# A change to a kernel

A Trainium2 kernel in raw Bass. Each change is traced through the code before it is run; then its result is given, and at the end why.

## The inputs

From the reference program:

~~~python
kernel_name = 'mk_flamingo_gated_d1_seqx_r8_75d11d'
~~~

The reference program's inputs, by name, type and shape:

~~~text
x: float32 [4, 512, 128]
ctx_1024: float32 [4, 77, 128]
mask_BxS2_bk0: bool [4, 77]
g_xattn: float32 [1]
g_ffn: float32 [1]
L0_xattn_W_Q: float32 [128, 128]
L0_xattn_b_Q: float32 [128]
L0_xattn_W_K: float32 [128, 128]
L0_xattn_b_K: float32 [128]
L0_xattn_W_V: float32 [128, 128]
L0_xattn_b_V: float32 [128]
L0_xattn_W_O: float32 [128, 128]
L0_xattn_b_O: float32 [128]
L0_ffn_Wr: float32 [128, 8]
L0_ffn_Wg: float32 [8, 128, 64]
L0_ffn_Wu: float32 [8, 128, 64]
L0_ffn_Wd: float32 [8, 64, 128]
L0_ffn_Sg: float32 [128, 128]
L0_ffn_Su: float32 [128, 128]
L0_ffn_Sd: float32 [128, 128]
L0_ffn_expert_bias: float32 [8]
~~~

## The kernel

This version passes the check below. Parts that the changes do not touch are left out, as marked.

~~~python
from contextlib import ExitStack
import concourse.bass as bass
from concourse import mybir
F32 = mybir.dt.float32
F32R = mybir.dt.float32r
U8 = mybir.dt.uint8
ALU = mybir.AluOpType
ACT = mybir.ActivationFunctionType
AX = mybir.AxisListType
P = 128
B = 4
S = 512
D = 128
NT = S // P
H = 16
DH = D // H
LK = 77
G = 4
HG = H // G
GR = HG * DH
TERMS = 3
KR = TERMS * GR
MR = 2 * HG
GK = HG * LK
HALF = 2 * GK
NC = 5
CH = 2 * NC
GS = 436
E = 8
FE = 64
EC = E * FE // P
FC = EC + 1
EPS = 1e-5
QB = 3
PR = 4
HR = 4
LAG = 2
CHUNKS = CH * B
FFN = FC * B
MAX_RUN = [2, 2, 2, 2, 2, 1, 1]
MAXJ = [(0, 6), (6, 12), (12, 16)]
def chunk_rows(c):
    return min(P, HALF - P * c)
def kx_parts(half, c):
    parts = []
    if P * c < GK:
        parts.append((2 * half, 2 * half * GS + P * c))
    if P * c + chunk_rows(c) > GK:
        parts.append((2 * half + 1, 2 * half * GS + P + P * c))
    return parts
STEP = {
    "ln1_stats": [None, None, 0, 6], "ln1_apply": [None, None, 1, 8],
    "t1": [None, None, 2, 12], "xnt": [None, None, 1, 12], "q": [None, None, 3, 14],
    "qh": [None, None, 2, 12], "ql": [None, None, 4, 14],
    "k": [None, None, 4, 14], "kx": [None, None, 4, 14], "vr": [1, 5, 8, 16], "den": [None, None, None, 16],
    "mx": [None, 0, 9, 20], "split_max": [None, 6, 16, 26], "mt": [None, 7, 17, 27],
    "inverse0": [9, 16, 25, 37], "normalise0": [10, 18, 27, 39], "inverse1": [12, 22, 31, None], "normalise1": [14, 24, 33, None],
    "last_normalise": [41, 42],
    "project": [15, 24, 34, 47], "residual": [15, 25, 35, 47], "ln2": [17, 27, 36, 48], "t2": [18, 28, 39, 49],
    "x2h": [17, 27, 38, 49], "x2l": [18, 28, 39, 49], "logits": [19, 29, 41, 50], "sum": [19, 30, 41, 49], "first_pick": [20, 31, 44, 49], "pick": [22, 32, 45, 50],
    "weights": [24, 34, 46, 52], "rt": [27, 35, 48, 54],
    "wo": [0], "bo": [1], "bias": [6],
}
def due(stage, step):
    return [b for b, at in enumerate(STEP[stage]) if at == step]
def max_due(step):
    return [(b, n) for b in range(B) if STEP["mx"][b] is not None and 0 <= step - STEP["mx"][b] < len(MAX_RUN)
            for n in range(sum(MAX_RUN[:step - STEP["mx"][b]]), sum(MAX_RUN[:step - STEP["mx"][b] + 1]))]
def repeats_due(step):
    return [(b, i) for b in range(B) for i in range(2) if STEP["vr"][b] + i == step]
def drain_order():
    order = [("k", 0), ("k", 1)] + [("mx", 0, n) for n in range(3 * NT)] + [("mt", 0)]
    for step in range(CHUNKS + FFN):
        if step >= CHUNKS:
            order.append(("up", step - CHUNKS))
        order += [("mx", b, n) for b, n in max_due(step)]
        for stage in ("mt", "k"):
            order += [(stage, b) for b in due(stage, step)]
        order += [("vr", b, i) for b, i in repeats_due(step)]
        order += [("rt", b) for b in due("rt", step)]
    return order
DRAIN = {use: n for n, use in enumerate(drain_order())}
def ffn_chunk(n):
    b, k = n // FC, n % FC
    return b, (k - 1) % FC if b < B - 1 else k
def build(nc, x, ctx, mask, mask_t, g_att, g_ffn, w_q, b_q, b_qx, w_k, b_k, w_v, b_v, w_o, b_o,
          w_r, w_g, w_u, w_d, s_g, s_u, s_d, e_bias, out):
    with ExitStack() as stack:
        def sb(name, shape, dt=F32):
            return stack.enter_context(nc.sbuf_tensor(name, shape, dt))
        def ps(name):
            return stack.enter_context(nc.psum_tensor(name, [P, 512], F32))
        def sem(name):
            return stack.enter_context(nc.semaphore(name))
        X = sb("X", [P, B, NT, D])
        XR = sb("XR", [P, B, NT, D])
        CTX = sb("CTX", [LK, B, D])
        MASK8 = sb("MASK8", [LK, B, LK], U8); MASKT = sb("MASKT", [LK, B], U8)
        WQ = sb("WQ", [D, D]); WK = sb("WK", [D, D]); WV = sb("WV", [D, D]); WO = sb("WO", [D, D])
        BQ = sb("BQ", [D, 1]); BV = sb("BV", [D, 1]); BO = sb("BO", [P, D])
        BK = sb("BK", [KR, G]); BQX = sb("BQX", [KR, G])
        GATES = sb("GATES", [P, 2]); TG = sb("TG", [P, 2])
        WR = sb("WR", [D, E]); EB = sb("EB", [P, E])
        WGU = sb("WGU", [D, 2, FC * P])
        WD = sb("WD", [P, FC, D])
        ID = sb("ID", [P, P])
        NEG_HALF = sb("NEG_HALF", [P, NT]); EULER = sb("EULER", [P, NT])
        RANK = sb("RANK", [P, E])
        WKX = sb("WKX", [D, G, TERMS, GR])
        WOG = sb("WOG", [D, D])
        BVB = sb("BVB", [D, P])
        BIAS = sb("BIAS", [P, D])
        SEL = sb("SEL", [LK, 3, LK])
        VER = sb("VER", [P, NC, B])
        BD = sb("BD", [P, NC, H // 2, DH])
        MK = sb("MK", [KR, HG])
        MI = sb("MI", [P, HG])
        MIH = sb("MIH", [2 * H, H])
        SELE0 = sb("SELE0", [2 * E, E])
        SELE = sb("SELE", [2 * E, E, FE], F32R)
        WGUH = sb("WGUH", [D, 2, FC * P], F32R); WGUL = sb("WGUL", [D, 2, FC * P], F32R)
        WRX = sb("WRX", [D, 2, E], F32R)
        WDG = sb("WDG", [P, FC, D])
        INV = sb("INV", [LK, B, LK]); RV = sb("RV", [LK, B])
        NV = sb("NV", [LK, B]); NV1 = sb("NV1", [LK, B]); RNV = sb("RNV", [LK, B])
        VC = sb("VC", [LK, B]); ALLM = sb("ALLM", [LK, B]); VE = sb("VE", [LK, B])
        AI = sb("AI", [LK, B, 2, LK])
        CTK = sb("CTK", [D, B, LK]); CTV = sb("CTV", [D, B, 3 * LK])
        ST1 = sb("ST1", [P, B, NT, 6]); MV1 = sb("MV1", [P, B, NT, 2])
        VE1 = sb("VE1", [P, B, NT]); RS1 = sb("RS1", [P, B, NT])
        XN = sb("XN", [P, 2, NT, D]); XNT = sb("XNT", [D, 2, S])
        QH = sb("QH", [D, 2, S], F32R); QL = sb("QL", [D, 2, S], F32R)
        QX = sb("QX", [KR + MR, QB, G, S], F32R)
        KF = sb("KF", [KR, 2, G, LK]); KS = sb("KS", [KR, 2, G, LK], F32R)
        KX = sb("KX", [KR + MR, QB, G * GS], F32R)
        VBD = sb("VBD", [P, QB, NC, 2, P])
        MX = sb("MX", [P, B, NT, H])
        MHL = sb("MHL", [P, B, NT, G, 2, HG], F32R)
        MT = sb("MT", [2 * H, 2, S], F32R)
        PROB = sb("PROB", [P, PR, S])
        LD = sb("LD", [P, S]); RD = sb("RD", [P, S])
        AT = sb("AT", [D, S])
        ST2 = sb("ST2", [P, B, NT, 6]); MV2 = sb("MV2", [P, B, NT, 2])
        VE2 = sb("VE2", [P, B, NT]); RS2 = sb("RS2", [P, B, NT])
        XN2 = sb("XN2", [P, NT, D])
        X2H = sb("X2H", [D, B, S], F32R); X2L = sb("X2L", [D, B, S], F32R)
        WQX = PROB[:, 0, 0:TERMS * D].rearrange("p (g j r) -> p g j r", g=G, j=TERMS)
        IND = X2L[0:2 * H].rearrange("p b s -> p (b s)")[:, S:S + H * LK]
        LG = sb("LG", [P, B, NT, E]); LG2 = sb("LG2", [P, B, NT, E])
        EQ = sb("EQ", [P, B, 2, NT, E]); CA = sb("CA", [P, B, 2, NT, E]); OH = sb("OH", [P, B, 2, NT, E])
        M12 = sb("M12", [P, B, 2, NT]); RK = sb("RK", [P, B, 2, NT])
        DM = sb("DM", [P, B, NT]); EX = sb("EX", [P, B, NT]); SM = sb("SM", [P, B, NT])
        W1 = sb("W1", [P, B, NT]); W2 = sb("W2", [P, B, NT])
        RA = sb("RA", [P, B, NT, E]); RB = sb("RB", [P, B, NT, E]); RW = sb("RW", [P, B, NT, E])
        RHL = sb("RHL", [P, B, NT, 2, E], F32R)
        RWT = sb("RWT", [2 * E, B, S], F32R)
        AR = sb("AR", [P, 2, S])
        SL, HID, OUT = XNT, PROB, XN
# ... lines 159 to 172 left out
        const_ready = sem("const_ready")
        xb_ready = sem("xb_ready"); rs1_ready = sem("rs1_ready"); rs2_ready = sem("rs2_ready")
        ex_ready = sem("ex_ready"); wffn_ready = sem("wffn_ready")
        dve = sem("dve")
        prep = sem("prep")
# ... lines 178 to 183 left out
        xn2_ready = sem("xn2_ready"); x2l_ready = sem("x2l_ready"); lg_ready = sem("lg_ready")
# ... lines 185 to 193 left out
        t1_done = sem("t1_done"); q_done = sem("q_done"); bo_done = sem("bo_done")
# ... lines 195 to 199 left out
        CONST_ID, CONST_PAD, CONST_BD, CONST_RANK = 1, 2, 4, 5
        Q0_BANK = [sring[0], sring[1], acc[0], acc[1]]
        block = stack.enter_context(nc.Block())
        def tok(ap, b):
            return ap.rearrange("b (p t) d -> b p t d", t=NT)[b]
        def col(ap):
            return ap.rearrange("(p o) -> p o", o=1)
        def on_all(ap, n):
            return ap.rearrange("(o k) -> o k", o=1).to_broadcast([n, ap.shape[0]])
        @block.sync
        def _(sp):
            sp.dma_start(X[:, 0], tok(x, 0)).then_inc(d_x[0], 16)
            sp.dma_start(MASK8[:], mask.rearrange("(o b) k -> o b k", o=1).to_broadcast([LK, B, LK])).then_inc(d_mask, 16)
            sp.dma_start(MASKT[:], mask_t).then_inc(d_mask, 16)
            sp.dma_start(CTX[:], ctx.rearrange("b k d -> k b d")).then_inc(d_ctx, 16)
            sp.dma_start(X[:, 1], tok(x, 1)).then_inc(d_x[1], 16)
            sp.dma_start(WV[:], w_v).then_inc(d_wv, 16)
            sp.dma_start(BQ[:], col(b_q)).then_inc(d_bq1, 16)
            sp.dma_start(X[:, 2], tok(x, 2)).then_inc(d_x[2], 16)
            sp.dma_start(X[:, 3], tok(x, 3)).then_inc(d_x[3], 16)
            def send_q(b):
                if b >= QB:
                    sp.wait_ge(s_done, CH * (b - QB + 1))
                sp.wait_ge(qh_ready, b)
                for term, src in enumerate((QH, QH, QL)):
                    if src is QL:
                        sp.wait_ge(ql_ready, b)
                    for g in range(G):
                        rows = slice(GR * g, GR * g + GR)
                        sp.dma_start(QX[GR * term:GR * term + GR, b % QB, g, :].bitcast(F32),
                                     src[rows, b % 2, :].bitcast(F32)).then_inc(d_q[b], 16)
            def send_max(b):
                if b >= QB:
                    sp.wait_ge(s_done, CH * (b - QB + 1))
                sp.wait_ge(drained, DRAIN[("mt", b)] + 1)
                for g in range(G):
                    sp.dma_start(QX[KR:KR + MR, b % QB, g, :].bitcast(F32),
                                 MT[MR * g:MR * g + MR, b % 2, :].bitcast(F32)).then_inc(d_m[b], 16)
            sp.dma_start(WGU[:, 0, 0:EC * P].rearrange("d (e f) -> d e f", e=E), w_g.rearrange("e d f -> d e f")).then_inc(d_ffn, 16)
            sp.dma_start(WGU[:, 1, 0:EC * P].rearrange("d (e f) -> d e f", e=E), w_u.rearrange("e d f -> d e f")).then_inc(d_ffn, 16)
            sp.dma_start(WGU[:, 0, EC * P:], s_g).then_inc(d_ffn, 16)
            sp.dma_start(WGU[:, 1, EC * P:], s_u).then_inc(d_ffn, 16)
            sp.dma_start(WD[:, 0:EC, :], w_d.rearrange("(c e) f d -> (e f) c d", c=EC)).then_inc(d_ffn, 16)
            sp.dma_start(WD[:, EC, :], s_d).then_inc(d_ffn, 16)
            sp.dma_start(WR[:], w_r).then_inc(d_ffn, 16)
            send_q(1)
            for now in range(CHUNKS):
                for b in due("q", now):
                    send_q(b)
                for b in due("mt", now):
                    send_max(b)
            for b in range(B - 1):
                sp.wait_ge(out_ready, b + 1)
                sp.dma_start(tok(out, b), OUT[:, b % 2]).then_inc(d_out[b], 16)
            for half in range(2):
                tiles = slice(NT // 2 * half, NT // 2 * (half + 1))
                sp.wait_ge(out_ready, B + half)
                sp.dma_start(tok(out, B - 1)[:, tiles], OUT[:, (B - 1) % 2, tiles]).then_inc(d_out[B - 1], 16)
            for b in range(B):
                sp.wait_ge(d_out[b], 32 if b == B - 1 else 16)
        @block.gpsimd
        def _(pool):
            steps = [0]
            def step(ins):
                steps[0] += 1
                ins.then_inc(pool_step, 1)
                pool.wait_ge(pool_step, steps[0])
            step(pool.memset(ID[:], 0.0))
            pool.affine_select(out=ID[:], in_=ID[:], compare_op=ALU.not_equal, fill=1.0, base=0,
                               pattern=[[-1, P]], channel_multiplier=1).then_inc(const_ready, 1)
            step(pool.memset(NEG_HALF[:], -0.5))
            step(pool.memset(EULER[:], 2.718281828459045))
            for term in range(TERMS):
                pool.dma_start(BK[GR * term:GR * term + GR, :], b_k).then_inc(d_bk, 16)
            def rstd(mv, ve, rs, b, ready):
                step(pool.tensor_scalar(ve[:, b], mv[:, b, :, 1], EPS, None, ALU.add))
                pool.tensor_tensor(rs[:, b], ve[:, b], NEG_HALF[:], ALU.pow).then_inc(ready, 1)
            pool.wait_ge(var1_ready, 1)
            rstd(MV1, VE1, RS1, 0, rs1_ready)
            pad = KX[:].rearrange("p s (g c) -> p (s g) c", g=G)[:, :, GK:GS]
            pool.memset(pad.bitcast(F32), 0.0).then_inc(const_ready, 1)
            pool.wait_ge(var1_ready, 2)
            rstd(MV1, VE1, RS1, 1, rs1_ready)
            step(pool.memset(BD[:], 1.0))
            step(pool.affine_select(out=BD[:], in_=BD[:], compare_op=ALU.is_ge, fill=0.0, base=0,
                                    pattern=[[P, NC], [-LK, H // 2], [0, DH]], channel_multiplier=1))
            pool.affine_select(out=BD[:], in_=BD[:], compare_op=ALU.is_ge, fill=0.0, base=LK - 1,
# ... lines 287 to 298 left out
            def residual_bias(b):
                pool.wait_ge(d_x[b], 16)
                pool.wait_ge(bias_ready, 1)
                pool.tensor_tensor(XR[:, b], X[:, b], BIAS[:].unsqueeze(1).to_broadcast([P, NT, D]), ALU.add).then_inc(xb_ready, 1)
            def denominators(b):
                if b == 0:
                    pool.wait_ge(ver_ready, 1)
                if b >= QB:
                    pool.wait_ge(pv_done, CH * (b - QB + 1))
                pool.tensor_tensor(VBD[:, b % QB].rearrange("p c a (t n) -> p c (a t) n", t=2)[:, :, 1:3], BD[:].rearrange("p c h d -> p c (h d)").unsqueeze(2).to_broadcast([P, NC, 2, D // 2]),
                                   VER[:, :, b:b + 1].unsqueeze(3).to_broadcast([P, NC, 2, D // 2]), ALU.mult).then_inc(den_ready, 1)
            pool.wait_ge(d_ffn, 16 * 7)
            pool.tensor_copy(WGUH[:], WGU[:]).then_inc(wffn_ready, 1)
            pool.tensor_copy(WRX[:, 0], WR[:]).then_inc(wffn_ready, 1)
            pool.wait_ge(wffn_ready, 2)
            pool.tensor_tensor(WRX[:, 1], WR[:], WRX[:, 0].bitcast(F32), ALU.subtract).then_inc(wffn_ready, 1)
            pool.tensor_tensor(WGUL[:], WGU[:], WGUH[:].bitcast(F32), ALU.subtract).then_inc(wffn_ready, 1)
            pool.wait_ge(tanh_ready, 1)
            pool.tensor_scalar(WDG[:], WD[:], TG[:, 1:2], None, ALU.mult).then_inc(wffn_ready, 1)
            pool.wait_ge(const_ready, CONST_RANK)
            denominators(0)
            pool.wait_ge(var1_ready, 3)
            rstd(MV1, VE1, RS1, 2, rs1_ready)
            denominators(1)
            pool.wait_ge(var1_ready, 4)
            rstd(MV1, VE1, RS1, 3, rs1_ready)
            residual_bias(0)
            denominators(2)
            for now in range(CHUNKS + FFN):
                for b in due("project", now):
                    if b + 1 < B:
                        residual_bias(b + 1)
                for b in due("den", now):
                    denominators(b)
                for b in due("residual", now):
                    pool.wait_ge(var2_ready, b + 1)
                    rstd(MV2, VE2, RS2, b, rs2_ready)
                for b in due("pick", now):
                    pool.wait_ge(dm_ready, b + 1)
                    pool.tensor_tensor(EX[:, b], EULER[:], DM[:, b], ALU.pow).then_inc(ex_ready, 1)
        @block.scalar
        def _(act):
            nc.scalar.preload_act_table_set("natural_log_exp_and_others")
            act.dma_start(WQ[:], w_q).then_inc(d_wq, 16)
            act.dma_start(WK[:], w_k).then_inc(d_wk, 16)
            for term in range(TERMS):
                act.dma_start(BQX[GR * term:GR * term + GR, :], b_qx).then_inc(d_bq, 16)
            def repeated(wx, w):
                return act.activation(wx, w[:].rearrange("p (g r) -> p g r", g=G).unsqueeze(2).to_broadcast([D, G, TERMS, GR]), ACT.Copy)
            act.wait_ge(d_wq, 16)
            repeated(WQX, WQ).then_inc(wqx_ready, 1)
            act.wait_ge(d_wk, 16)
            repeated(WKX[:], WK).then_inc(wqx_ready, 1)
            def xnt(b):
                act.wait_ge(t1_done, b + 1)
                if b == 2:
                    act.wait_ge(q0_done, G)
                if b == 3:
                    act.wait_ge(q_done, 1)
                act.activation(XNT[:, b % 2], pre[:], ACT.Copy).then_inc(xnt_ready, 1)
            def qh(b):
                act.wait_ge(q_done, b)
                if b >= 3:
                    act.wait_ge(d_q[b - 2], 16 * TERMS * G)
                act.activation(QH[:, b % 2], pre[:], ACT.Identity, bias=BQ[:]).then_inc(qh_ready, 1)
            def first_context(pair):
                act.wait_ge(ct_done, pair + 1)
                pairs = slice(2 * pair, 2 * pair + 2)
                both = post[:, 0:4 * LK].rearrange("p (b a k) -> p b a k", b=2, a=2)
                act.activation(CTK[:, pairs], both[:, :, 0], ACT.Copy).then_inc(ct_ready, 1)
                act.activation(CTV[:, pairs].rearrange("p b (r k) -> p b r k", r=3),
                               both[:, :, 1].unsqueeze(2).to_broadcast([D, 2, 3, LK]), ACT.Copy).then_inc(cv_ready, 1)
                if pair == 1:
                    act.activation(VER[:].rearrange("p c b -> p (c b)"), post[:, 4 * LK:4 * LK + NC * B], ACT.Copy).then_inc(ver_ready, 1)
            def first_queries(g):
                act.wait_ge(q0_done, g + 1)
                act.activation(QX[0:KR, 0, g], Q0_BANK[g][0:KR, :], ACT.Identity, bias=BQX[:, g:g + 1]).then_inc(q0h_ready, 1)
            def indicator(s):
                act.activation(KX[KR:KR + MR, s].rearrange("p (g c) -> p g c", g=G)[:, :, 0:GK]
                               .rearrange("p g (h k) -> p g h k", h=HG),
                               MI[KR:KR + MR, :].unsqueeze(1).unsqueeze(3).to_broadcast([MR, G, HG, LK]),
                               ACT.Copy).then_inc(ind_ready, 1)
            def kx(b, heads=range(HG)):
                act.wait_ge(ks_ready, b + 1)
                if b >= QB:
                    act.wait_ge(s_done, CH * (b - QB + 1))
                for h in heads:
                    act.activation(KX[0:KR, b % QB].rearrange("p (g c) -> p g c", g=G)[:, :, LK * h:LK * h + LK],
                                   KS[:, b % 2].bitcast(F32), ACT.Copy, scale=MK[:, h:h + 1]).then_inc(kx_ready, 1)
            def exp(n):
                rows = chunk_rows(n % NC)
                act.wait_ge(s_done, n + 1)
                if n >= PR:
                    act.wait_ge(pv_done, n - PR + 1)
                act.activation(PROB[0:rows, n % PR], sring[n % 2][0:rows, :], ACT.Exp, scale=DH ** -0.5).then_inc(exp_ready, 1)
            def inverse(b, half):
                n = 2 * b + half
                num, den = (slice(0, 64), slice(64, P)) if half == 0 else (slice(64, P), slice(0, 64))
                act.wait_ge(pv_done, NC * (n + 1))
                act.activation(LD[num], acc[n % 2][den, :], ACT.Ln).then_inc(ln_ready, 1)
                act.wait_ge(ln_ready, n + 1)
                if n >= 2:
                    act.wait_ge(at_ready, n - 1)
                act.activation(RD[num], LD[num], ACT.Exp, scale=-1.0).then_inc(rd_ready, 1)
            def x2h(b):
                act.wait_ge(t2_done, b + 1)
                act.activation(X2H[:, b], post[:], ACT.Copy).then_inc(x2h_ready, 1)
            xnt(0)
# ... lines 407 to 417 left out
            act.wait_ge(prep, PREP_MIH)
            act.activation(IND.rearrange("p (h k) -> p h k", h=H), MIH[:].unsqueeze(2).to_broadcast([2 * H, H, LK]), ACT.Copy).then_inc(ind_ready, 1)
            indicator(1)
            first_context(1)
            act.wait_ge(d_gate, 32)
            act.activation(TG[:], GATES[:], ACT.Tanh).then_inc(tanh_ready, 1)
            nc.scalar.preload_act_table_set("natural_log_exp_and_others")
            indicator(2)
            indicator(0)
            def silu(n):
                act.wait_ge(gate_done, n + 1)
                if n >= 2:
                    act.wait_ge(drained, DRAIN[("up", n - 2)] + 1)
                act.activation(SL[:, n % 2], sring[n % 2][:], ACT.Silu).then_inc(silu_ready, 1)
            for now in range(CHUNKS + FFN):
                if now < CHUNKS:
                    exp(now)
                else:
                    silu(now - CHUNKS)
                for half in range(2):
                    for b in due(f"inverse{half}", now):
                        inverse(b, half)
                for b in due("xnt", now):
                    xnt(b)
                for b in due("qh", now):
                    qh(b)
                for b in range(2, B):
                    if 0 <= now - STEP["kx"][b] < HG:
                        kx(b, [now - STEP["kx"][b]])
                for b in due("x2h", now):
                    x2h(b)
        @block.vector
        def _(v):
            steps = [0]
            def step(ins):
                steps[0] += 1
                ins.then_inc(dve, 1)
                v.wait_ge(dve, steps[0])
            def mark(ins):
                steps[0] += 1
                ins.then_inc(dve, 1)
                return steps[0]
            def stats(src, st, mv, b, ready):
                for t in range(NT):
                    m = mark(v.bn_stats(st[:, b, t], src[:, b, t]))
                v.wait_ge(dve, m)
                for t in range(NT):
                    last = v.bn_aggr(mv[:, b, t], st[:, b, t])
                    if t < NT - 1:
                        mark(last)
                last.then_inc(ready, 1)
            def ln1_stats(b):
                v.wait_ge(d_x[b], 16)
                stats(X, ST1, MV1, b, var1_ready)
            def ln1_apply(b):
                v.wait_ge(rs1_ready, b + 1)
                if b >= 2:
                    v.wait_ge(t1_done, b - 1)
                for t in range(NT):
                    v.tensor_scalar(XN[:, b % 2, t], X[:, b, t], MV1[:, b, t, 0:1], RS1[:, b, t:t + 1],
                                    ALU.subtract, ALU.mult).then_inc(xn_ready, 1)
            def ql(b):
                v.wait_ge(q_done, b)
                v.wait_ge(qh_ready, b)
                if b >= 3:
                    v.wait_ge(d_q[b - 2], 16 * TERMS * G)
                v.scalar_tensor_tensor(QL[:, b % 2], pre[:], BQ[:], QH[:, b % 2].bitcast(F32), ALU.add, ALU.subtract).then_inc(ql_ready, 1)
            def first_queries(g):
                lo = slice(2 * GR, KR)
                v.wait_ge(q0h_ready, g + 1)
                v.scalar_tensor_tensor(QX[lo, 0, g], Q0_BANK[g][lo, :], BQX[lo, g:g + 1], QX[lo, 0, g].bitcast(F32),
                                       ALU.add, ALU.subtract).then_inc(q0l_ready, 1)
            def full(use):
                v.wait_ge(filled, DRAIN[use] + 1)
                return dring[DRAIN[use] % 2]
            def keys_k(b):
                bank = full(("k", b))
                v.tensor_tensor(KF[:, b % 2], bank[0:KR, 0:GK].rearrange("p (g k) -> p g k", g=G),
                                BK[:].unsqueeze(2).to_broadcast([KR, G, LK]), ALU.add).then_inc(drained, 1)
                v.wait_ge(drained, DRAIN[("k", b)] + 1)
                if b >= 2:
                    v.wait_ge(kx_ready, HG * (b - 1))
                step(v.tensor_copy(KS[:, b % 2], KF[:, b % 2]))
                lo = slice(GR, 2 * GR)
                v.tensor_tensor(KS[lo, b % 2], KF[lo, b % 2], KS[lo, b % 2].bitcast(F32), ALU.subtract).then_inc(ks_ready, 1)
            def keys_vr(b, i):
                bank = full(("vr", b, i))
                first, last = 4 * i, min(4 * i + 4, NC)
                if i == 0 and b >= QB:
                    v.wait_ge(pv_done, CH * (b - QB + 1))
                v.tensor_tensor(VBD[:, b % QB, first:last].rearrange("p c a (t n) -> p c (a t) n", t=2)[:, :, 0:4:3],
                                bank[:, 0:(last - first) * D].rearrange("p (c a n) -> p c a n", a=2, n=D // 2),
                                BD[:, first:last].rearrange("p c h d -> p c (h d)").unsqueeze(2).to_broadcast([P, last - first, 2, D // 2]),
                                ALU.mult).then_inc(drained, 1)
            def maximum(b, n):
                bank = full(("mx", b, n))
                h0, h1 = MAXJ[n % 3]
                v.tensor_reduce(MX[:, b, n // 3, h0:h1], bank[:, 0:(h1 - h0) * LK].rearrange("p (h k) -> p h k", k=LK), AX.X, ALU.max).then_inc(drained, 1)
            def split_max(b):
                v.wait_ge(drained, DRAIN[("mx", b, 3 * NT - 1)] + 1)
                mx = MX[:, b].rearrange("p t (g r) -> p (t g) r", g=G)
                hl = MHL[:, b].rearrange("p t g m r -> p (t g) m r")
                step(v.tensor_scalar(hl[:, :, 0, :], mx, -1.0, None, ALU.mult))
                v.scalar_tensor_tensor(hl[:, :, 1, :], mx, -1.0, hl[:, :, 0, :].bitcast(F32), ALU.mult, ALU.subtract).then_inc(mhl_ready, 1)
            def max_rows(b):
                bank = full(("mt", b))
                if b == 2:
                    v.wait_ge(s_done, CH)
                if b == 3:
                    v.wait_ge(d_m[1], 16 * G)
                v.tensor_copy(MT[:, b % 2], bank[0:2 * H, :]).then_inc(drained, 1)
            def normalise(b, half):
                n = 2 * b + half
                num = slice(0, 64) if half == 0 else slice(64, P)
                v.wait_ge(rd_ready, n + 1)
                if b >= 1:
                    v.wait_ge(o_done, b)
                v.tensor_tensor(AT[num], acc[n % 2][num, :], RD[num], ALU.mult).then_inc(at_ready, 1)
            def last_normalise(part):
                n = 2 * B - 1
                num, den, toks = slice(64, P), slice(0, 64), slice(S // 2 * part, S // 2 * (part + 1))
                v.wait_ge(pv_done, NC * (n + 1))
                v.wait_ge(at_ready, n - 1)
                step(v.reciprocal(RD[num, toks], acc[n % 2][den, toks]))
                v.wait_ge(o_done, B - 1)
                last = v.tensor_tensor(AT[num, toks], acc[n % 2][num, toks], RD[num, toks], ALU.mult)
                if part == 0:
                    mark(last)
                else:
                    last.then_inc(at_ready, 1)
            def residual(b):
                v.wait_ge(o_done, b + 1)
                v.wait_ge(xb_ready, b + 1)
                v.tensor_tensor(XR[:, b].rearrange("p t d -> p (t d)"), post[:], XR[:, b].rearrange("p t d -> p (t d)"), ALU.add).then_inc(x1_ready, 1)
                v.wait_ge(x1_ready, b + 1)
                stats(XR, ST2, MV2, b, var2_ready)
            def ln2_apply(b):
                v.wait_ge(rs2_ready, b + 1)
                if b >= 1:
                    v.wait_ge(t2_done, b)
                for t in range(NT):
                    v.tensor_scalar(XN2[:, t], XR[:, b, t], MV2[:, b, t, 0:1], RS2[:, b, t:t + 1],
                                    ALU.subtract, ALU.mult).then_inc(xn2_ready, 1)
            def x2l(b):
                v.wait_ge(x2h_ready, b + 1)
                v.tensor_tensor(X2L[:, b], post[:], X2H[:, b].bitcast(F32), ALU.subtract).then_inc(x2l_ready, 1)
            def over_experts(a):
                return a.unsqueeze(2).to_broadcast([P, NT, E])
            def over_tiles(a):
                return a.unsqueeze(1).to_broadcast([P, NT, E])
            def pick(b, k, logits):
                step(v.tensor_reduce(M12[:, b, k], logits, AX.X, ALU.max))
                step(v.tensor_tensor(EQ[:, b, k], logits, over_experts(M12[:, b, k]), ALU.is_equal))
                step(v.tensor_tensor(CA[:, b, k], EQ[:, b, k], over_tiles(RANK[:]), ALU.mult))
                step(v.tensor_reduce(RK[:, b, k], CA[:, b, k], AX.X, ALU.max))
                step(v.tensor_tensor(OH[:, b, k], over_tiles(RANK[:]), over_experts(RK[:, b, k]), ALU.is_equal))
            def logit_sum(b):
                v.wait_ge(lg_done, b + 1)
                v.tensor_reduce(LG2[:, b], post[:, 0:NT * 2 * E].rearrange("p (t m e) -> p t e m", t=NT, m=2), AX.X, ALU.add).then_inc(lg_ready, 1)
            def first_pick(b):
                v.wait_ge(lg_ready, b + 1)
                v.wait_ge(const_ready, CONST_RANK)
                step(v.tensor_tensor(LG[:, b], LG2[:, b], over_tiles(EB[:]), ALU.add))
                pick(b, 0, LG[:, b])
                step(v.scalar_tensor_tensor(LG2[:, b], OH[:, b, 0], -3.0e38, LG[:, b], ALU.mult, ALU.add))
            def second_pick(b):
                pick(b, 1, LG2[:, b])
                v.tensor_tensor(DM[:, b], M12[:, b, 1], M12[:, b, 0], ALU.subtract).then_inc(dm_ready, 1)
            def route_weights(b):
                v.wait_ge(ex_ready, b + 1)
                step(v.tensor_scalar(SM[:, b], EX[:, b], 1.0, None, ALU.add))
                step(v.reciprocal(W1[:, b], SM[:, b]))
                step(v.tensor_tensor(W2[:, b], EX[:, b], W1[:, b], ALU.mult))
                mark(v.tensor_tensor(RA[:, b], OH[:, b, 0], over_experts(W1[:, b]), ALU.mult))
                step(v.tensor_tensor(RB[:, b], OH[:, b, 1], over_experts(W2[:, b]), ALU.mult))
                step(v.tensor_tensor(RW[:, b], RA[:, b], RB[:, b], ALU.add))
                step(v.tensor_copy(RHL[:, b, :, 0], RW[:, b]))
                v.tensor_tensor(RHL[:, b, :, 1], RW[:, b], RHL[:, b, :, 0].bitcast(F32), ALU.subtract).then_inc(rhl_ready, 1)
            def finish_rows(b):
                v.wait_ge(y_done, b + 1)
                if b >= 2:
                    v.wait_ge(d_out[b - 2], 16)
                bank = y_bank[b % 2]
                v.tensor_tensor(OUT[:, b % 2].rearrange("p t d -> p (t d)"), bank[:], XR[:, b].rearrange("p t d -> p (t d)"), ALU.add).then_inc(out_ready, 1)
            v.wait_ge(const_ready, CONST_ID)
            v.tensor_reduce(MK[:], ID[0:KR, 0:KR].rearrange("p (j h d) -> p h j d", j=TERMS, h=HG), AX.XY, ALU.add).then_inc(prep, 1)
            v.tensor_reduce(MI[KR:KR + MR], ID[KR:KR + MR, KR:KR + MR].rearrange("p (j h) -> p h j", h=HG), AX.X, ALU.add).then_inc(prep, 1)
            v.tensor_reduce(MIH[:].rearrange("p (g h) -> p g h", g=G), ID[0:2 * H, 0:2 * H].rearrange("p (g j h) -> p g h j", g=G, j=2), AX.X, ALU.add).then_inc(prep, 1)
            v.tensor_reduce(SELE0[:], ID[0:2 * E, 0:2 * E].rearrange("p (j e) -> p e j", j=2), AX.X, ALU.add).then_inc(prep, 1)
            v.tensor_copy(SEL[:], ID[0:LK, 0:LK].unsqueeze(1).to_broadcast([LK, 3, LK])).then_inc(prep, 1)
            v.wait_ge(prep, PREP_SELE0)
            v.tensor_copy(SELE[:], SELE0[:].unsqueeze(2).to_broadcast([2 * E, E, FE])).then_inc(prep, 1)
            ln1_stats(0)
            v.wait_ge(d_mask, 32)
            mark(v.tensor_scalar(VC[:], MASKT[:], -1.0, 1.0, ALU.mult, ALU.add))
            step(v.tensor_copy(INV[:], MASK8[:]))
            step(v.tensor_reduce(NV[:], INV[:], AX.X, ALU.add))
            step(v.tensor_scalar(NV1[:], NV[:], -1.0, float(LK), ALU.mult, ALU.add))
            ln1_apply(0)
            mark(v.tensor_scalar(ALLM[:], NV1[:], 0.0, None, ALU.is_equal))
            step(v.tensor_scalar(NV1[:], NV1[:], 1.0, None, ALU.max))
            ident = ID[0:LK, 0:LK].unsqueeze(1).to_broadcast([LK, B, LK])
            step(v.reciprocal(RNV[:], NV1[:]))
            mark(v.tensor_tensor(VE[:], VC[:], ALLM[:], ALU.add))
            step(v.tensor_tensor(RV[:], RNV[:], VC[:], ALU.mult))
            mark(v.tensor_tensor(AI[:, :, 1], ident, VE[:].unsqueeze(2).to_broadcast([LK, B, LK]), ALU.mult))
            def mixing(b0, b1):
                for b in range(b0, b1):
                    mark_a = mark(v.scalar_tensor_tensor(AI[:, b, 0], ID[0:LK, 0:LK], VC[:, b:b + 1], ID[0:LK, 0:LK], ALU.mult, ALU.mult))
                v.wait_ge(dve, mark_a)
                for b in range(b0, b1):
                    last = v.scalar_tensor_tensor(AI[:, b, 0], INV[:, b], RV[:, b:b + 1], AI[:, b, 0], ALU.mult, ALU.add)
                    if b < b1 - 1:
                        mark(last)
                last.then_inc(prep, 1)
# ... lines 633 to 649 left out
            def hidden(n):
# ... lines 651 to 659 left out
                if n == FFN - 1:
                    for at in (slice(0, S // 2), slice(S // 2, S)):
                        v.tensor_tensor(HID[:, n % HR, at], SL[:, n % 2, at], bank[:, at], ALU.mult).then_inc(last_hidden, 1)
                elif c == FC - 1:
                    v.tensor_tensor(HID[:, n % HR], SL[:, n % 2], bank[:], ALU.mult).then_inc(drained, 1)
                else:
                    v.wait_ge(rw_done, EC * b + c + 1)
                    v.tensor_tensor(AR[:, n % 2], SL[:, n % 2], rw_bank[:], ALU.mult).then_inc(ar_ready, 1)
                    v.wait_ge(ar_ready, EC * b + c + 1)
                    v.tensor_tensor(HID[:, n % HR], AR[:, n % 2], bank[:], ALU.mult).then_inc(drained, 1)
            for now in range(CHUNKS + FFN):
                if now >= CHUNKS:
# ... lines 672 to 683 left out
                for _ in due("wo", now):
                    v.wait_ge(tanh_ready, 1)
                    v.wait_ge(d_att, 64)
                    v.tensor_scalar(WOG[:], WO[:], TG[:, 0:1], None, ALU.mult).then_inc(prep, 1)
                    v.tensor_copy(BVB[:], BV[:].to_broadcast([D, P])).then_inc(prep, 1)
                for _ in due("bias", now):
                    v.wait_ge(bo_done, 1)
                    v.scalar_tensor_tensor(BIAS[:], BO[:], TG[:, 0:1], post[:, 0:D], ALU.mult, ALU.add).then_inc(bias_ready, 1)
                for b in due("mt", now):
                    max_rows(b)
                for b in due("k", now):
                    keys_k(b)
                for b, i in repeats_due(now):
                    keys_vr(b, i)
                for b in due("residual", now):
                    residual(b)
                for b in due("ln2", now):
                    ln2_apply(b)
                for b in due("x2l", now):
                    x2l(b)
                for b in due("ln1_stats", now):
                    ln1_stats(b)
                for b in due("ln1_apply", now):
                    ln1_apply(b)
                for b in due("sum", now):
                    logit_sum(b)
                for b in due("first_pick", now):
                    first_pick(b)
                for b in due("pick", now):
                    second_pick(b)
                for b in due("weights", now):
                    route_weights(b)
                for b in due("rt", now):
                    v.tensor_copy(RWT[:, b], full(("rt", b))[0:2 * E, :]).then_inc(drained, 1)
                if now > CHUNKS + FC and (now - CHUNKS) % FC == LAG:
                    finish_rows((now - CHUNKS) // FC - 1)
            v.wait_ge(d_out[B - 3], 16)
            for half in range(2):
                v.wait_ge(y_done, B + half)
                tiles = slice(NT // 2 * half, NT // 2 * (half + 1))
                v.tensor_tensor(OUT[:, (B - 1) % 2, tiles], (y_bank[(B - 1) % 2], post)[half][:].rearrange("p (t d) -> p t d", t=NT)[:, tiles],
                                XR[:, B - 1, tiles], ALU.add).then_inc(out_ready, 1)
        @block.tensor
        def _(pe):
            def drained_bank(use):
                n = DRAIN[use]
                if n >= 2:
                    pe.wait_ge(drained, n - 1)
                return dring[n % 2]
            def t1(b):
                pe.wait_ge(xn_ready, NT * (b + 1))
                if b == 1:
                    pe.wait_ge(xnt_ready, 1)
                if b >= 2:
                    pe.wait_ge(qh_ready, b - 1)
                    pe.wait_ge(ql_ready, b - 1)
                for t in range(NT):
                    last = pe.transpose(pre[:, P * t:P * t + P], XN[:, b % 2, t], ID[:])
                last.then_inc(t1_done, 1)
            def q(b):
                pe.wait_ge(xnt_ready, b + 1)
                pe.matmul(pre[:], WQ[:], XNT[:, b % 2], start=True, stop=True).then_inc(q_done, 1)
            def context(pair):
                if pair > 0:
                    pe.wait_ge(cv_ready, pair)
                for b in (2 * pair, 2 * pair + 1):
                    at = 2 * LK * (b - 2 * pair)
                    last = pe.matmul(post[:, at:at + 2 * LK], CTX[:, b], AI[:, b].rearrange("p a k -> p (a k)"), start=True, stop=True)
                if pair == 1:
                    for c in range(NC):
                        at = P * c % LK
                        last = pe.matmul(post[:, 4 * LK + B * c:4 * LK + B * c + B], SEL[:].rearrange("p a k -> p (a k)")[:, at:at + P], VE[:],
                                         start=True, stop=True)
                last.then_inc(ct_done, 1)
            def first_queries(g):
                pe.matmul(Q0_BANK[g][0:KR, :], WQX[:, g].rearrange("p j r -> p (j r)"), XNT[:, 0], start=True, stop=True).then_inc(q0_done, 1)
            def keys_k(b):
                bank = drained_bank(("k", b))
                pe.wait_ge(ct_ready, b // 2 + 1)
                for g in range(G):
                    last = pe.matmul(bank[0:KR, LK * g:LK * g + LK], WKX[:, g].rearrange("p a r -> p (a r)"), CTK[:, b],
                                     start=True, stop=True)
                last.then_inc(filled, 1)
            def keys_vr(b, i):
                bank = drained_bank(("vr", b, i))
                pe.wait_ge(cv_ready, b // 2 + 1)
                for c in range(4 * i, min(4 * i + 4, NC)):
                    at = P * c % LK
                    last = pe.matmul(bank[:, D * (c - 4 * i):D * (c - 4 * i + 1)], CTV[:, b, at:at + P], WV[:], start=True, stop=True)
                last.then_inc(filled, 1)
# ... lines 774 to 785 left out
            def max_rows(b):
                bank = drained_bank(("mt", b))
                pe.wait_ge(mhl_ready, b + 1)
                for t in range(NT):
                    last = pe.transpose(bank[0:2 * H, P * t:P * t + P], MHL[:, b, t].rearrange("p g m r -> p (g m r)").bitcast(F32), ID[:])
                last.then_inc(filled, 1)
# ... lines 792 to 821 left out
            def project(b):
                pe.wait_ge(at_ready, 2 * b + 2)
                pe.wait_ge(*((lg_ready, b) if b >= 1 else (bias_ready, 1)))
                for t in range(NT):
                    last = pe.matmul(post[:, D * t:D * t + D], AT[:, P * t:P * t + P], WOG[:], start=True, stop=True)
                last.then_inc(o_done, 1)
            def t2(b):
                pe.wait_ge(xn2_ready, NT * (b + 1))
                for t in range(NT):
                    last = pe.transpose(post[:, P * t:P * t + P], XN2[:, t], ID[:])
                last.then_inc(t2_done, 1)
            def logits(b):
                pe.wait_ge(x2l_ready, b + 1)
                if b == 0:
                    pe.wait_ge(wffn_ready, 3)
                for t in range(NT):
                    toks = slice(P * t, P * t + P)
                    at = 2 * E * t
                    pe.matmul(post[:, at:at + 2 * E], X2H[:, b, toks], WRX[:].rearrange("d m e -> d (m e)"), start=True, stop=False)
                    last = pe.matmul(post[:, at:at + E], X2L[:, b, toks], WRX[:, 0], start=False, stop=True)
                last.then_inc(lg_done, 1)
            def routing_rows(b):
                pe.wait_ge(rhl_ready, b + 1)
                bank = drained_bank(("rt", b))
                for t in range(NT):
                    last = pe.transpose(bank[0:2 * E, P * t:P * t + P], RHL[:, b, t].rearrange("p m e -> p (m e)").bitcast(F32), ID[:])
                last.then_inc(filled, 1)
            def split_product(bank, w, c, b, done):
                at = slice(P * c, P * c + P)
                for k, (wt, xt) in enumerate(((WGUH, X2H), (WGUH, X2L), (WGUL, X2H))):
                    last = pe.matmul(bank[:], wt[:, w, at], xt[:, b], start=(k == 0), stop=(k == 2))
                last.then_inc(done, 1)
# ... lines 854 to 962 left out
def kernel(**inputs):
# ... lines 964 to 972 left out
    for name in names:
# ... lines 974 to 981 left out
        for i, a in enumerate(views):
            arrays[f"in{i}_{name}"] = a
            args.append(nc.dram_tensor(f"in{i}_{name}", a.shape, mybir.dt.from_np(a.dtype), kind="ExternalInput").ap())
    result = nc.dram_tensor("out_0", (B, S, D), F32, kind="ExternalOutput").ap()
# ... lines 986 to 988 left out
~~~

## The check

Each version is built for the chip and then run in the instruction-level simulator with its race detector on. The run must end, and the outputs must be finite and agree with the reference within bounds. A version can fail by a data race, a semaphore race, a deadlock, NaN or inf, wrong values, a read of memory that it has not written, or a refusal by the build. The simulator fills memory that was never written with NaN and refuses most reads of bytes that still belong to an earlier tile. The race detector takes semaphore waits and drains, with what follows from them, as order. Queue order serves between TensorE's matmuls and transposes, except in the row-tile case below; on another engine it does not order a compute instruction's write after an earlier compute instruction's read, whatever the distance. It also counts as data races, when nothing orders them, two engines on one PSUM bank and 32-partition quadrant, reads included; two matmuls from different row tiles of one tiling mode into one bank and quadrant; and two Pool instructions in which different Q7 cores both read or both write the same 16 partitions, the cores being counted from each operand's start partition. A wait on an engine's compute instruction covers its earlier compute instructions. Most reads of SBUF or PSUM bytes last written under another tensor's name are refused, padding included.

## Change 1, to the kernel above

~~~diff
--- before.py
+++ after.py
@@ -49,7 +49,7 @@
         parts.append((2 * half + 1, 2 * half * GS + P + P * c))
     return parts
 STEP = {
-    "ln1_stats": [None, None, 0, 6], "ln1_apply": [None, None, 1, 8],
+    "ln1_stats": [None, None, 0, 6], "ln1_apply": [None, None, 0, 8],
     "t1": [None, None, 2, 12], "xnt": [None, None, 1, 12], "q": [None, None, 3, 14],
     "qh": [None, None, 2, 12], "ql": [None, None, 4, 14],
     "k": [None, None, 4, 14], "kx": [None, None, 4, 14], "vr": [1, 5, 8, 16], "den": [None, None, None, 16],
@@ -104,7 +104,7 @@
         WGU = sb("WGU", [D, 2, FC * P])
         WD = sb("WD", [P, FC, D])
         ID = sb("ID", [P, P])
-        NEG_HALF = sb("NEG_HALF", [P, NT]); EULER = sb("EULER", [P, NT])
+        NEG_HALF = sb("NEG_HALF", [P, NT]); EULER = sb("EULER", [P, NT]); MINUS = sb("MINUS", [P, NT])
         RANK = sb("RANK", [P, E])
         WKX = sb("WKX", [D, G, TERMS, GR])
         WOG = sb("WOG", [D, D])
@@ -127,7 +127,7 @@
         AI = sb("AI", [LK, B, 2, LK])
         CTK = sb("CTK", [D, B, LK]); CTV = sb("CTV", [D, B, 3 * LK])
         ST1 = sb("ST1", [P, B, NT, 6]); MV1 = sb("MV1", [P, B, NT, 2])
-        VE1 = sb("VE1", [P, B, NT]); RS1 = sb("RS1", [P, B, NT])
+        VE1 = sb("VE1", [P, B, NT]); RS1 = sb("RS1", [P, B, NT]); SH1 = sb("SH1", [P, B, NT])
         XN = sb("XN", [P, 2, NT, D]); XNT = sb("XNT", [D, 2, S])
         QH = sb("QH", [D, 2, S], F32R); QL = sb("QL", [D, 2, S], F32R)
         QX = sb("QX", [KR + MR, QB, G, S], F32R)
@@ -141,7 +141,7 @@
         LD = sb("LD", [P, S]); RD = sb("RD", [P, S])
         AT = sb("AT", [D, S])
         ST2 = sb("ST2", [P, B, NT, 6]); MV2 = sb("MV2", [P, B, NT, 2])
-        VE2 = sb("VE2", [P, B, NT]); RS2 = sb("RS2", [P, B, NT])
+        VE2 = sb("VE2", [P, B, NT]); RS2 = sb("RS2", [P, B, NT]); SH2 = sb("SH2", [P, B, NT])
         XN2 = sb("XN2", [P, NT, D])
         X2H = sb("X2H", [D, B, S], F32R); X2L = sb("X2L", [D, B, S], F32R)
         WQX = PROB[:, 0, 0:TERMS * D].rearrange("p (g j r) -> p g j r", g=G, j=TERMS)
@@ -269,11 +269,17 @@
                                pattern=[[-1, P]], channel_multiplier=1).then_inc(const_ready, 1)
             step(pool.memset(NEG_HALF[:], -0.5))
             step(pool.memset(EULER[:], 2.718281828459045))
+            step(pool.memset(MINUS[:], -1.0))
             for term in range(TERMS):
                 pool.dma_start(BK[GR * term:GR * term + GR, :], b_k).then_inc(d_bk, 16)
             def rstd(mv, ve, rs, b, ready):
                 step(pool.tensor_scalar(ve[:, b], mv[:, b, :, 1], EPS, None, ALU.add))
                 pool.tensor_tensor(rs[:, b], ve[:, b], NEG_HALF[:], ALU.pow).then_inc(ready, 1)
+            def rstd_shift(mv, ve, rs, sh, b, ready):
+                step(pool.tensor_scalar(ve[:, b], mv[:, b, :, 1], EPS, None, ALU.add))
+                step(pool.tensor_tensor(rs[:, b], ve[:, b], NEG_HALF[:], ALU.pow))
+                step(pool.tensor_tensor(sh[:, b], mv[:, b, :, 0], rs[:, b], ALU.mult))
+                pool.tensor_scalar(sh[:, b], sh[:, b], -1.0, None, ALU.mult).then_inc(ready, 1)
             pool.wait_ge(var1_ready, 1)
             rstd(MV1, VE1, RS1, 0, rs1_ready)
             pad = KX[:].rearrange("p s (g c) -> p (s g) c", g=G)[:, :, GK:GS]
@@ -307,6 +313,18 @@
                     pool.wait_ge(pv_done, CH * (b - QB + 1))
                 pool.tensor_tensor(VBD[:, b % QB].rearrange("p c a (t n) -> p c (a t) n", t=2)[:, :, 1:3], BD[:].rearrange("p c h d -> p c (h d)").unsqueeze(2).to_broadcast([P, NC, 2, D // 2]),
                                    VER[:, :, b:b + 1].unsqueeze(3).to_broadcast([P, NC, 2, D // 2]), ALU.mult).then_inc(den_ready, 1)
+            def over_experts(a):
+                return a.unsqueeze(2).to_broadcast([P, NT, E])
+            def route_weights(b):
+                step(pool.tensor_tensor(EX[:, b], EULER[:], DM[:, b], ALU.pow))
+                step(pool.tensor_scalar(SM[:, b], EX[:, b], 1.0, None, ALU.add))
+                step(pool.tensor_tensor(W1[:, b], SM[:, b], MINUS[:], ALU.pow))
+                step(pool.tensor_tensor(W2[:, b], EX[:, b], W1[:, b], ALU.mult))
+                step(pool.tensor_tensor(RA[:, b], OH[:, b, 0], over_experts(W1[:, b]), ALU.mult))
+                step(pool.tensor_tensor(RB[:, b], OH[:, b, 1], over_experts(W2[:, b]), ALU.mult))
+                step(pool.tensor_tensor(RW[:, b], RA[:, b], RB[:, b], ALU.add))
+                step(pool.tensor_copy(RHL[:, b, :, 0], RW[:, b]))
+                pool.tensor_tensor(RHL[:, b, :, 1], RW[:, b], RHL[:, b, :, 0].bitcast(F32), ALU.subtract).then_inc(rhl_ready, 1)
             pool.wait_ge(d_ffn, 16 * 7)
             pool.tensor_copy(WGUH[:], WGU[:]).then_inc(wffn_ready, 1)
             pool.tensor_copy(WRX[:, 0], WR[:]).then_inc(wffn_ready, 1)
@@ -318,10 +336,10 @@
             pool.wait_ge(const_ready, CONST_RANK)
             denominators(0)
             pool.wait_ge(var1_ready, 3)
-            rstd(MV1, VE1, RS1, 2, rs1_ready)
+            rstd_shift(MV1, VE1, RS1, SH1, 2, rs1_ready)
             denominators(1)
             pool.wait_ge(var1_ready, 4)
-            rstd(MV1, VE1, RS1, 3, rs1_ready)
+            rstd_shift(MV1, VE1, RS1, SH1, 3, rs1_ready)
             residual_bias(0)
             denominators(2)
             for now in range(CHUNKS + FFN):
@@ -332,10 +350,10 @@
                     denominators(b)
                 for b in due("residual", now):
                     pool.wait_ge(var2_ready, b + 1)
-                    rstd(MV2, VE2, RS2, b, rs2_ready)
+                    rstd_shift(MV2, VE2, RS2, SH2, b, rs2_ready)
                 for b in due("pick", now):
                     pool.wait_ge(dm_ready, b + 1)
-                    pool.tensor_tensor(EX[:, b], EULER[:], DM[:, b], ALU.pow).then_inc(ex_ready, 1)
+                    route_weights(b)
         @block.scalar
         def _(act):
             nc.scalar.preload_act_table_set("natural_log_exp_and_others")
@@ -424,6 +442,17 @@
             nc.scalar.preload_act_table_set("natural_log_exp_and_others")
             indicator(2)
             indicator(0)
+            def ln1_apply(b, tiles):
+                act.wait_ge(rs1_ready, b + 1)
+                act.wait_ge(t1_done, b - 1)
+                for t in tiles:
+                    act.activation(XN[:, b % 2, t], X[:, b, t], ACT.Identity, bias=SH1[:, b, t:t + 1], scale=RS1[:, b, t:t + 1]).then_inc(xn_ready, 1)
+            def ln2_apply(b, tiles):
+                act.wait_ge(rs2_ready, b + 1)
+                if b >= 1:
+                    act.wait_ge(t2_done, b)
+                for t in tiles:
+                    act.activation(XN2[:, t], XR[:, b, t], ACT.Identity, bias=SH2[:, b, t:t + 1], scale=RS2[:, b, t:t + 1]).then_inc(xn2_ready, 1)
             def silu(n):
                 act.wait_ge(gate_done, n + 1)
                 if n >= 2:
@@ -437,6 +466,11 @@
                 for half in range(2):
                     for b in due(f"inverse{half}", now):
                         inverse(b, half)
+                for i in range(2):
+                    for b in due("ln1_apply", now - i):
+                        ln1_apply(b, (2 * i, 2 * i + 1))
+                    for b in due("ln2", now - i):
+                        ln2_apply(b, (2 * i, 2 * i + 1))
                 for b in due("xnt", now):
                     xnt(b)
                 for b in due("qh", now):
@@ -471,8 +505,6 @@
                 stats(X, ST1, MV1, b, var1_ready)
             def ln1_apply(b):
                 v.wait_ge(rs1_ready, b + 1)
-                if b >= 2:
-                    v.wait_ge(t1_done, b - 1)
                 for t in range(NT):
                     v.tensor_scalar(XN[:, b % 2, t], X[:, b, t], MV1[:, b, t, 0:1], RS1[:, b, t:t + 1],
                                     ALU.subtract, ALU.mult).then_inc(xn_ready, 1)
@@ -551,13 +583,6 @@
                 v.tensor_tensor(XR[:, b].rearrange("p t d -> p (t d)"), post[:], XR[:, b].rearrange("p t d -> p (t d)"), ALU.add).then_inc(x1_ready, 1)
                 v.wait_ge(x1_ready, b + 1)
                 stats(XR, ST2, MV2, b, var2_ready)
-            def ln2_apply(b):
-                v.wait_ge(rs2_ready, b + 1)
-                if b >= 1:
-                    v.wait_ge(t2_done, b)
-                for t in range(NT):
-                    v.tensor_scalar(XN2[:, t], XR[:, b, t], MV2[:, b, t, 0:1], RS2[:, b, t:t + 1],
-                                    ALU.subtract, ALU.mult).then_inc(xn2_ready, 1)
             def x2l(b):
                 v.wait_ge(x2h_ready, b + 1)
                 v.tensor_tensor(X2L[:, b], post[:], X2H[:, b].bitcast(F32), ALU.subtract).then_inc(x2l_ready, 1)
@@ -583,16 +608,6 @@
             def second_pick(b):
                 pick(b, 1, LG2[:, b])
                 v.tensor_tensor(DM[:, b], M12[:, b, 1], M12[:, b, 0], ALU.subtract).then_inc(dm_ready, 1)
-            def route_weights(b):
-                v.wait_ge(ex_ready, b + 1)
-                step(v.tensor_scalar(SM[:, b], EX[:, b], 1.0, None, ALU.add))
-                step(v.reciprocal(W1[:, b], SM[:, b]))
-                step(v.tensor_tensor(W2[:, b], EX[:, b], W1[:, b], ALU.mult))
-                mark(v.tensor_tensor(RA[:, b], OH[:, b, 0], over_experts(W1[:, b]), ALU.mult))
-                step(v.tensor_tensor(RB[:, b], OH[:, b, 1], over_experts(W2[:, b]), ALU.mult))
-                step(v.tensor_tensor(RW[:, b], RA[:, b], RB[:, b], ALU.add))
-                step(v.tensor_copy(RHL[:, b, :, 0], RW[:, b]))
-                v.tensor_tensor(RHL[:, b, :, 1], RW[:, b], RHL[:, b, :, 0].bitcast(F32), ALU.subtract).then_inc(rhl_ready, 1)
             def finish_rows(b):
                 v.wait_ge(y_done, b + 1)
                 if b >= 2:
@@ -697,22 +712,16 @@
                     keys_vr(b, i)
                 for b in due("residual", now):
                     residual(b)
-                for b in due("ln2", now):
-                    ln2_apply(b)
                 for b in due("x2l", now):
                     x2l(b)
                 for b in due("ln1_stats", now):
                     ln1_stats(b)
-                for b in due("ln1_apply", now):
-                    ln1_apply(b)
                 for b in due("sum", now):
                     logit_sum(b)
                 for b in due("first_pick", now):
                     first_pick(b)
                 for b in due("pick", now):
                     second_pick(b)
-                for b in due("weights", now):
-                    route_weights(b)
                 for b in due("rt", now):
                     v.tensor_copy(RWT[:, b], full(("rt", b))[0:2 * E, :]).then_inc(drained, 1)
                 if now > CHUNKS + FC and (now - CHUNKS) % FC == LAG:
~~~

### Trace

1. The hunks in order.
 - `STEP["ln1_apply"]`: image 2 moves from step 1 to step 0.
 - New SBUF `MINUS` [P, NT], `SH1` and `SH2` [P, B, NT]: 16 + 64 + 64 bytes per partition.
 - Pool: a memset of `MINUS`, the new `rstd_shift`, and `route_weights` moved to Pool (buffers `EX`, `SM`, `W1`, `W2`, `RA`, `RB`, `RW`, `RHL`; semaphore `rhl_ready`). Images 2 and 3 of LN1 and all of LN2 use `rstd_shift`.
 - ACT: new `ln1_apply(b, tiles)` and `ln2_apply(b, tiles)`, writing `XN` and `XN2` and incrementing `xn_ready` and `xn2_ready`. They are issued in two halves, `for i in range(2)` with `due(..., now - i)`.
 - Vector: `ln1_apply` loses its `t1_done` wait. `ln2_apply`, `route_weights` and the three loop calls are removed.

2. `MINUS` and the Pool helpers. `step(pool.memset(MINUS[:], -1.0))` finishes before the queue goes on, and the name is written once before any `pow`. `rstd_shift` steps `ve`, `rs` and `sh`, then scales `sh` in place with the `ready` increment. Each producer is waited on through `pool_step`, and all operands are SBUF starting at partition 0. The increment on the last op follows the completed `rs` write, so `rs1_ready` covers both `RS1` and `SH1`. The value is -mean·rstd, which makes `scale*x + bias` equal (x-mean)·rstd; the Trainium skill's ScalarE page gives ACTIVATE that form, with [128,1] pointer operands for scale and bias. Legal and numerically the same.

3. Can the ACT `ln1_apply(2)` at step 0 race on `XN[:, 0]` or on `xn_ready`? It waits `rs1_ready >= 3` and `t1_done >= 1`. `t1(0)` was the reader of slot 0, so the overwrite is ordered. `rs1_ready` 3 follows Pool's `var1_ready >= 3`, which follows the vector `ln1_stats(2)` inside the main loop. The vector applies for images 0 and 1 belong to the prologue (the call for 1 would sit in the omitted part; only 2 and 3 have steps), so they precede that in the vector queue, and a wait on an engine's compute instruction covers its earlier compute instructions. Increments 9 to 16 therefore follow 1 to 8. `X[:, 2]` is ordered through vector's `d_x[2]` wait. The vector's dropped `if b >= 2` wait concerns no remaining image there.

4. Does the halved LN1 apply stall ACT? For image 2: step 0 issues tiles 0,1 and step 1 issues tiles 2,3, taking `xn_ready` to 12. `xnt(2)` is due at step 1 and waits `t1_done >= 3`; `t1(2)` waits `xn_ready >= 12`. The ln1 block stands before `for b in due("xnt", now)`, so the second half is already issued in trip 1. For image 3: steps 8 and 9, with `xnt` at 12. At `now - i` = -1 nothing matches. This pair holds in queue order.

5. The same question for LN2: are all four tiles issued before ACT waits on something that needs them? `STEP["ln2"]` is [17, 27, 36, 48] and `STEP["x2h"]` is [17, 27, 38, 49]. Trip by trip for image 0 on the ACT queue:
 - now = 17, i = 0: `due("ln2", 17)` gives image 0, and `ln2_apply(0, (0, 1))` makes two increments, so `xn2_ready` = 2.
 - now = 17, i = 1: `due("ln2", 16)` is empty.
 - now = 17, further down: `for b in due("x2h", now): x2h(b)` gives image 0, whose first line is `act.wait_ge(t2_done, b + 1)`, that is `t2_done >= 1`.
 - now = 18, i = 1: `due("ln2", 17)` would give `ln2_apply(0, (2, 3))` and raise `xn2_ready` to 4.

6. Who raises `t2_done` to 1? PE `t2(0)` opens with `pe.wait_ge(xn2_ready, NT * (b + 1))`, which is 4, and its last transpose increments `t2_done`. `xn2_ready` stands at 2. The vector's `ln2_apply`, formerly the source of four increments at step 17, is deleted with its loop call, so only the ACT function remains among the printed lines. ACT is blocked in trip 17 on `t2_done`; the two missing increments lie behind that wait on the same in-order queue, in trip 18. PE is blocked on `xn2_ready`. The cycle is ACT `x2h(0)` → PE `t2(0)` → ACT `ln2_apply(0, (2, 3))` → ACT `x2h(0)`. The PE loop is left out, but no placement of `t2` in it can help, since the wait count is inside `t2` itself. Before the change vector issued all four tiles independently of ACT, so the same `x2h` step could be served.

7. Is it peculiar to image 0? Image 1 has `ln2` 27 and `x2h` 27, the same cycle. Image 2 has halves at 36 and 37 against `x2h` at 38, and image 3 has 48 and 49 with the ln2 block ahead of `x2h` in trip 49; those two would be served.

8. Remaining places. Pool `route_weights` waits `dm_ready`, which comes after vector's picks of `OH` and the differences; every later Pool op is stepped and `rhl_ready` closes it. `W1 = SM^-1` matches the reciprocal. The removed `ex_ready` wait went with its reader, since `EX` is now Pool-local. `STEP["weights"]` is merely unused. These run from step 22, after the stall. The LN2 overwrite of `XN2` waits `t2_done >= b`, so its reads are ordered, and `XR` and `MV2` are covered through `var2_ready` and `rs2_ready`. The two-engine ownership of `xn2_ready` does not arise, as ACT alone increments it.

9. Weighing. No race or unwritten read appears up to ACT trip 17: the LN1 half is ordered, the new buffers are written first, and the Pool chains are stepped. At trip 17 the wait cycle of step 6 is certain on every schedule, because it depends only on queue order and counts 2 against 4. The forecast is a hang, with the simulator finding ACT on `t2_done` and PE on `xn2_ready`.

Verdict before the run: it deadlocks (chance of passing: 3 in 100).

### Result

The version deadlocked.

~~~text
DeadlockException: Deadlock detected!
simulate(): machine quiescent with 33 timeline(s) still parked — deadlock:
  core 0 I-123: parked on SemWait { wait: SyncWait { sync_type: semaphore, id: 146, ant_name: Some("drained"), wait_mode: sem_ge_imm, wait_value: Some(64), wait_reg: None }, receive_overhead_ns: 0 }
  core 0 I-1656: parked on SemWait { wait: SyncWait { sync_type: semaphore, id: 150, ant_name: Some("xn2_ready"), wait_mode: sem_ge_imm, wait_value: Some(4), wait_reg: None }, receive_overhead_ns: 29 }
  core 0 I-238: parked on SemWait { wait: SyncWait { sync_type: semaphore, id: 153, ant_name: Some("dm_ready"), wait_mode: sem_ge_imm, wait_value: Some(1), wait_reg: None }, receive_overhead_ns: 35 }
[cut]
~~~

## Trying a fix

Steps 5 to 7 found it: I-1656, parked on xn2_ready >= 4, is PE t2(0), while ACT `x2h(0)` waits ahead of tiles 2 and 3. Image 1 repeats it at 27. All four tiles must precede `x2h`; the LN1 halves already precede `xnt`.

~~~diff
--- before.py
+++ after.py
@@ -470,6 +470,6 @@
                     for b in due("ln1_apply", now - i):
                         ln1_apply(b, (2 * i, 2 * i + 1))
-                    for b in due("ln2", now - i):
-                        ln2_apply(b, (2 * i, 2 * i + 1))
+                for b in due("ln2", now):
+                    ln2_apply(b, range(NT))
                 for b in due("xnt", now):
                     xnt(b)
~~~

ACT now makes all four increments in trips 17, 27, 36 and 48, each before the matching `x2h`, so `t2` is served without needing a later ACT trip. Counts, memory and the stepped Pool chains stay the same, and `var2_ready` with `rs2_ready` still orders the reuse of `post`. The remaining risk is a fault after trip 17, in the Pool routing or the left-out PE order, that the hang hid; it looks small. Chance of passing: 86 in 100.

The patched version passed the check.

The run confirms that the loop over `due("ln2", now)` cures the deadlock in the simulator; the patched version was not run on a chip. It gives up one part of the change: the LN2 apply is no longer split over two trips, for images 2 and 3 as well, which step 7 found served. The LN1 halves and the Pool work stay. The `x2h` entries of `STEP` for images 0 and 1 are another place where a mend might be tried; whether it works rests in part on the PE loop, which is left out.

## Why change 1 failed

The rule comes from the code: one engine's program passes its waits in order, so a wait cannot be met by something it issues later. Before the change the vector queue issued all the LN2 tiles, so ACT's wait in `x2h` held none of them back. A chip would hang as well: the cycle is made of semaphore waits alone, and the Trainium skill's debugging page names unsatisfiable waits as a cause of hangs.

The trace in hindsight. The forecast was right, and by the real cause. Steps 5 and 6 decided it and hold: the trip-by-trip count of ACT's queue, and PE's wait inside `t2` itself, which no unseen loop order can change. The printed part of the message shows PE's wait on `xn2_ready`; ACT's wait on `t2_done` is not among its lines and follows from the code. The patched version bears the cycle out for images 0 and 1. It does not test what step 7 says of images 2 and 3, because it issues their four tiles together too.

Step 2 says too much with "numerically the same": the two forms are equal in algebra but round at different points, and the check compares within bounds. Step 3 rested partly on left-out lines for the prologue call of image 1's apply. The failing run settles nothing about the Pool chain of step 8, since `dm_ready` was still awaited at 1; the patched version keeps that chain and passed.

To carry over. When work is moved to another engine and split over loop trips, check that its last part is issued on that queue before any wait there that depends, through another engine, on the full count.
